# A change to a kernel

A Trainium2 kernel in raw Bass. Each change is traced through the code before it is run; then its result is given, and at the end why.

## The inputs

From the reference program:

~~~python
kernel_name = 'mk_flamingo_gated_d2_seqx_r8_7b5e3c'
~~~

The reference program's inputs, by name, type and shape:

~~~text
x: float32 [128, 64, 128]
ctx_1024: float32 [128, 64, 128]
g_xattn: float32 [2]
g_ffn: float32 [2]
L0_xattn_Wq: float32 [128, 128]
L0_xattn_bq: float32 [128]
L0_xattn_Wk: float32 [128, 128]
L0_xattn_bk: float32 [128]
L0_xattn_Wv: float32 [128, 128]
L0_xattn_bv: float32 [128]
L0_xattn_Wo: float32 [128, 128]
L0_xattn_bo: float32 [128]
L0_ffn_gate_weight: float32 [8, 128]
L0_ffn_W1: float32 [8, 128, 512]
L0_ffn_b1: float32 [8, 512]
L0_ffn_W2: float32 [8, 512, 128]
L0_ffn_b2: float32 [8, 128]
L0_ffn_Ws1: float32 [128, 512]
L0_ffn_bs1: float32 [512]
L0_ffn_Ws2: float32 [512, 128]
L0_ffn_bs2: float32 [128]
L1_xattn_Wq: float32 [128, 128]
L1_xattn_bq: float32 [128]
L1_xattn_Wk: float32 [128, 128]
L1_xattn_bk: float32 [128]
L1_xattn_Wv: float32 [128, 128]
L1_xattn_bv: float32 [128]
L1_xattn_Wo: float32 [128, 128]
L1_xattn_bo: float32 [128]
L1_ffn_gate_weight: float32 [32, 128]
L1_ffn_e_score_correction_bias: float32 [32]
L1_ffn_experts_gate_up: float32 [32, 128, 128]
L1_ffn_experts_down: float32 [32, 128, 64]
L1_ffn_shared_gate_w: float32 [128, 128]
L1_ffn_shared_up_w: float32 [128, 128]
L1_ffn_shared_down_w: float32 [128, 128]
~~~

## The kernel

This version passes the check below. Parts that the changes do not touch are left out, as marked.

~~~python
import concourse.bass as bass
from concourse import mybir
from contextlib import ExitStack
import math
F32 = mybir.dt.float32
F32R = mybir.dt.float32r
F16 = mybir.dt.float16
I32 = mybir.dt.int32
ALU = mybir.AluOpType
ACT = mybir.ActivationFunctionType
AX = mybir.AxisListType
NB, L, D = 128, 64, 128
T = NB * L
TG = 512
G = T // TG
TPG = TG // 128
# ... lines 17 to 31 left out
SCALE1 = 2.5
START = 1
SEMAPHORES = """
x_loaded0 x_loaded1 ctx_loaded0 ctx_loaded1 residual_loaded0 residual_loaded1 zeroed mean1 centred1 squared1 var1 log1 rstd1 normed1 mean2 centred2 squared2
var2 log2 rstd2 normed2 hi2 lo2 q_done k_done v_done q_out k_out v_out qk_hi qk_lo qk_stored
stacked0 stacked1 scored maxed shifted exped exped16 halved summed inverted v_scaled v_hi v_lo
exp_lo pv_done o_out projected x1_done x1_stored0 x1_stored1 routed logits_out scores_ready x_loaded
w_loaded0 w_loaded1 w_hi w_lo h_done gelu_done h_hi0 h_hi1 h_lo0 h_lo1 y_done0 y_done1 y_out0 y_out1
added0 added1 gates_loaded0 gates_loaded1 counted totalled stepped chosen gate_masks gates_stored
gate_products d_w_loaded d_c_loaded0 d_c_loaded1 d_mean d_centred d_squared d_var d_log d_rstd
# ... lines 42 to 48 stand in the diff
    if isinstance(n, int) and n <= START:
        return
# ... lines 51 to 56 stand in the diff
        lead(2 * r + 1, 1)
        lag(2 * r, 0)
        lead(2 * r + 2, 0)
        lag(2 * r + 1, 1)
    lead(G - 1, 1)
    lag(G - 2, 0)
    lag(G - 1, 1)
def attention(nc, sem, P, W, XH, XL, SC, xT, ctxT, scratch, x1_dram):
    with ExitStack() as ctx:
        def sb(name, shape, dt):
            return ctx.enter_context(nc.sbuf_tensor(name, shape, dt))
# ... lines 68 to 79 left out
        QM = sb("QM", [96, 2, QG, HQ, TG], F16)
# ... lines 81 to 103 left out
        qk_hi, qk_lo, qk_stored = sem("qk_hi"), sem("qk_lo"), sem("qk_stored")
        stacked = [sem("stacked0"), sem("stacked1")]
        scored, maxed, shifted = sem("scored"), sem("maxed"), sem("shifted")
        exped, exped16, halved, summed = sem("exped"), sem("exped16"), sem("halved"), sem("summed")
        inverted, v_scaled, v_hi, v_lo = sem("inverted"), sem("v_scaled"), sem("v_hi"), sem("v_lo")
        e_lo, pv_done, o_out = sem("exp_lo"), sem("pv_done"), sem("o_out")
        projected, x1_done = sem("projected"), sem("x1_done")
        x1_stored = [sem("x1_stored0"), sem("x1_stored1")]
        routed, logits_out = sem("routed"), sem("logits_out")
        STACK = 16 * (NVAR * HQ + NVAR)
# ... lines 114 to 121 stand in the diff
                before()
            for i in range(-1, 2):
                body(i, i % 2)
            with eng.Fori(1, (G - ahead) // 2) as r:
                body(2 * r, 0)
                body(2 * r + 1, 1)
            for i in range(G - ahead, G + 2):
                body(i, i % 2)
        def back(i, p, t, k):
            return (i, p, t - k) if t >= k else (i - 1, 1 - p, t - k + TPG)
        @block.sync
        def _(sp):
            def load_ctx(j, p):
                need(sp, v_done, START + (j - 1))
                nc.sync.dma_start(cg[:, p, :], ctxT[:, group(j)]).then_inc(c_loaded[p], 16)
            def load_x(j, p):
                need(sp, centred1, START + (j - 1))
                nc.sync.dma_start(xg[:, p, :], xT[:, group(j)]).then_inc(x_loaded[p], 16)
            def load_residual(j, p):
                need(sp, x1_stored[p], START + 8 * (j - p))
                nc.sync.dma_start(x1s[:, p, :], xT[:, group(j)]).then_inc(r_loaded[p], 16)
            def store(j, p):
                sp.wait_ge(centred2, START + j + 1)
                nc.sync.dma_start(x1_dram[:, group(j)], x1s[:, p, :]).then_inc(x1_stored[p], 16)
            def stack(j, p):
# ... lines 147 to 151 left out
                for var, half in enumerate((0, 1, 0)):
                    src = scratch[p, 0, half].rearrange("(g h d) t -> h d g t", g=QG, h=HQ)
                    for hh in range(HQ):
                        a = 32 * var + DH * hh
                        nc.sync.dma_start(QM[a:a + DH, p, :, hh, :], src[hh]).then_inc(stacked[p], 16)
                for var, half in enumerate((0, 0, 1)):
                    src = scratch[p, 1, half].rearrange("(g r) t -> r g t", g=QG)
                    nc.sync.dma_start(KS[32 * var:32 * var + 32, p, :, :], src).then_inc(stacked[p], 16)
            def body(i, p):
                if has(i + 3):
# ... lines 162 to 174 left out
            for p in range(2):
                sp.wait_ge(x1_stored[p], START + 8 * G)
        @block.gpsimd
        def _(pool):
            nc.gpsimd.memset(VH[:], 0.0).then_inc(zeroed, 1)
            nc.gpsimd.memset(VL[:], 0.0).then_inc(zeroed, 1)
            def halves(i, t):
                b, n = t % 2, TPG * i + t
                pool.wait_ge(exped, START + n + 1)
                need(pool, summed, START + (n - 1))
                nc.gpsimd.tensor_tensor(zh[:, b], ES[:, b, :, 0:L // 2], ES[:, b, :, L // 2:L],
                                        ALU.add).then_inc(halved, 1)
                pool.wait_ge(exped16, START + n + 1)
                need(pool, pv_done, START + (n - 1))
                nc.gpsimd.tensor_tensor(EL[:, b], ES[:, b], EH[:, b], ALU.subtract).then_inc(e_lo, 1)
            def x_low(j):
                pool.wait_ge(hi2, START + j + 1)
                nc.gpsimd.tensor_tensor(XL[:, group(j)], xn2[:], XH[:, group(j)].bitcast(F32),
                                        ALU.subtract).then_inc(lo2, 1)
            def body(i, p):
                for t in range(TPG):
                    if has(i):
                        halves(i, t)
                    if t == 3 and has(i - 2):
                        x_low(i - 2)
            groups(pool, body)
        def v_slot(V, b, u, a):
            flat = V[64 * u:64 * u + 64, b, 8 * a:8 * a + 8, :].rearrange("p h c -> p (h c)")
# ... lines 203 to 206 left out
        def _(dve):
            def centre1(j, p):
# ... lines 209 to 211 left out
                nc.vector.tensor_tensor(xc1[:], xg[:, p, :], BA, ALU.subtract).then_inc(centred1, 1)
            def norm1(j):
                dve.wait_ge(rstd1, START + j + 1)
                need(dve, q_done, START + j)
                nc.vector.tensor_tensor(xn1[:], xc1[:], sq1[:], ALU.mult).then_inc(normed1, 1)
            def split_qk(j, c):
# ... lines 218 to 221 left out
                nc.vector.tensor_tensor(qk16[:, c, 1], qk32[:, c, :], qk16[:, c, 0],
                                        ALU.subtract).then_inc(qk_lo, 1)
            def v_evac(j, p):
                dve.wait_ge(v_done, START + j + 1)
                need(dve, v_scaled, START + (TPG * j - TPG))
                nc.vector.tensor_tensor(v32[:, p], BA.rearrange("p (t c) -> p t c", t=TPG),
                                        W["bv0"][:].unsqueeze(1).to_broadcast([128, TPG, 128]),
                                        ALU.add).then_inc(v_out, 1)
            def soft(i, t):
# ... lines 231 to 233 left out
                nc.vector.tensor_reduce(mx[:, b], s, AX.X, ALU.max).then_inc(maxed, 1)
                dve.wait_ge(maxed, START + n + 1)
                nc.vector.tensor_tensor(s, s, mx[:, b].unsqueeze(2).to_broadcast([128, H, L]),
                                        ALU.subtract).then_inc(shifted, 1)
            def scale_v(j, p, t):
                b, n = t % 2, TPG * j + t
                dve.wait_ge(halved, START + n + 1)
                nc.vector.tensor_reduce(zz[:, b], zh[:, b], AX.X, ALU.add).then_inc(summed, 1)
# ... lines 242 to 245 left out
                nc.vector.tensor_tensor(vz[:, b].rearrange("p (h d) -> p h d", h=H),
                                        v32[:, p, t].rearrange("p (h d) -> p h d", h=H),
                                        rz[:, b].unsqueeze(2).to_broadcast([128, H, DH]),
                                        ALU.mult).then_inc(v_scaled, 1)
            def v_low(j, t):
                b, n = t % 2, TPG * j + t
                dve.wait_ge(v_hi, START + 4 * n + 4)
                for u in range(2):
                    for a in range(2):
                        nc.vector.tensor_tensor(v_slot(VL, b, u, a), v_from(u, b, a), v_slot(VH, b, u, a),
                                                ALU.subtract).then_inc(v_lo, 1)
            def x1(j, p):
                dve.wait_ge(projected, START + j + 1)
                dve.wait_ge(r_loaded[p], START + 8 * (j - p) + 16)
                nc.vector.scalar_tensor_tensor(out=x1s[:, p, :], in0=BC, scalar=W["bo0"][:, 0:1],
                                               in1=x1s[:, p, :], op0=ALU.add,
                                               op1=ALU.add).then_inc(x1_done, 1)
            def centre2(j, p):
                dve.wait_ge(mean2, START + j + 1)
                need(dve, squared2, START + j)
                nc.vector.tensor_tensor(xc2[:], x1s[:, p, :], BB, ALU.subtract).then_inc(centred2, 1)
            def norm2(j):
# ... lines 268 to 270 left out
                nc.vector.tensor_tensor(xn2[:], xc2[:], sq2[:], ALU.mult).then_inc(normed2, 1)
            def split2(j):
                dve.wait_ge(normed2, START + j + 1)
                nc.vector.tensor_copy(XH[:, group(j)], xn2[:]).then_inc(hi2, 1)
            def body(i, p):
# ... lines 276 to 300 left out
            def zero_stack():
                flat = QM[:].rearrange("p a b c d -> p (a b c d)").bitcast(I32)
                nc.vector.memset(flat, 0).then_inc(zeroed, 1)
            groups(dve, body, before=zero_stack)
        @block.scalar
        def _(act):
            def square(j, xc, sq, centred, squared, normed):
                act.wait_ge(centred, START + j + 1)
                need(act, normed, START + j)
                nc.scalar.activation(sq[:], xc[:], ACT.Square).then_inc(squared, 1)
            def rstd(j, bank, sq, var, log, rst):
# ... lines 312 to 338 left out
            def qk_evac(j, c):
                act.wait_ge(k_done if c else q_done, START + j + 1)
                need(act, qk_lo, START + (2 * j - 1 + c))
                nc.scalar.activation(qk32[:, c, :], BC if c else BA, ACT.Identity,
                                     bias=W["bk0" if c else "bq0"][:, 0:1]).then_inc(k_out if c else q_out, 1)
# ... lines 344 to 353 left out
            def body(i, p):
# ... lines 355 to 378 left out
        def _(pe):
# ... lines 380 to 382 left out
                nc.tensor.matmul(BA, W["mean"][:], xg[:, p, :], start=True, stop=True).then_inc(mean1, 1)
            def var_1(j):
                pe.wait_ge(squared1, START + j + 1)
                nc.tensor.matmul(BA, W["mean"][:], sq1[:], start=True, stop=True).then_inc(var1, 1)
# ... lines 387 to 389 left out
                nc.tensor.matmul(BB, W["mean"][:], x1s[:, p, :], start=True, stop=True).then_inc(mean2, 1)
            def var_2(j):
                pe.wait_ge(squared2, START + j + 1)
                nc.tensor.matmul(BB, W["mean"][:], sq2[:], start=True, stop=True).then_inc(var2, 1)
# ... lines 394 to 406 left out
            def score(i, p, t):
# ... lines 408 to 430 left out
            def project(j):
                pe.wait_ge(o_out, START + TPG * j + TPG)
                pe.wait_ge(k_out, START + (min(j + 3, G) if isinstance(j, int) else j + 3))
                need(pe, logits_out, START + j)
                out = BC.rearrange("p (t u l) -> p u t l", t=TPG, u=2)
                for u in range(2):
                    for a in range(2):
                        last = nc.tensor.matmul(out[:, u], W["wo0"][:, u, a, :], OS[:, :, a, :],
                                                start=(a == 0), stop=(a == 1))
                last.then_inc(projected, 1)
            def logits(j):
# ... lines 442 to 447 left out
            def body(i, p):
# ... lines 449 to 474 left out
def first_ffn(nc, sem, P, W, X, XH, XL, SC, experts, x1_dram, gate_dram):
    with ExitStack() as ctx:
        def sb(name, shape, dt):
            return ctx.enter_context(nc.sbuf_tensor(name, shape, dt))
        WR = sb("WR", [128, 2, RC0], F32)
# ... lines 480 to 505 left out
        flat = SC[:].rearrange("p e j -> p (e j)")
# ... lines 507 to 526 left out
            def _(act):
                act.wait_ge(scores_ready, START + 2)
                nc.scalar.activation(flat, flat, ACT.Exp).then_inc(scores_ready, 1)
            @block.sync
            def _(sp):
                nc.sync.dma_start(WR[:, 0], experts[0]).then_inc(w_loaded[0], 16)
                nc.sync.dma_start(WR[:, 1], experts[1]).then_inc(w_loaded[1], 16)
                nc.sync.dma_start(X[:], x1_dram).then_inc(x_loaded, 16)
# ... lines 535 to 558 left out
        def gelus(act, q, w, b, u, n):
            for c in range(FC):
# ... lines 561 to 563 left out
                nc.scalar.activation(HS[:, u, c, :], P[:, c, :], ACT.Gelu_apprx_tanh,
                                     bias=WR[:, w, WC0 + c:WC0 + c + 1]).then_inc(gelu_done, 1)
# ... lines 566 to 591 left out
        def add(pool, b, u, n):
# ... lines 593 to 612 left out
        with nc.Block() as block:
            @block.tensor
            def _(pe):
                pe.wait_ge(w_lo, START + 1)
                w1(pe, 0, 0, 0, 0, first=True)
                def ahead(b, u, n):
                    w1(pe, 0, 0, b, u)
                def here(b, u, n):
                    total(pe, 2 * b)
                    w2(pe, 0, u, n)
                    total(pe, 2 * b + 1)
                over_groups(pe, 0, ahead, here, lambda: w1(pe, 1, 1, 0, 0))
            @block.scalar
            def _(act):
                with act.Fori(0, HG) as r:
                    gelus(act, 0, 0, 2 * r, 0, r)
                    gelus(act, 0, 0, 2 * r + 1, 1, r)
            @block.gpsimd
            def _(pool):
                pool.wait_ge(x_loaded, START + 16)
                with pool.Fori(0, HG) as r:
                    add(pool, 2 * r, 0, r)
                    add(pool, 2 * r + 1, 1, r)
            @block.vector
            def _(dve):
# ... lines 638 to 655 left out
                def ahead(b, u, n):
# ... lines 657 to 666 left out
        on = HS[:, 0, 1, :]
        before = HS[:, 0, 2, :]
# ... lines 669 to 674 left out
        chosen, made, stored = sem("chosen"), sem("gate_masks"), sem("gates_stored")
# ... lines 676 to 678 left out
            def _(pool):
                nc.gpsimd.memset(GB[:, 0, 0:256], 1.0).then_inc(made, 1)
                pool.wait_ge(made, START + 1)
                nc.gpsimd.affine_select(out=TRI, in_=TRI, compare_op=ALU.is_gt, fill=0.0, base=0,
                                        pattern=[[1, 128]], channel_multiplier=-1).then_inc(made, 1)
                nc.gpsimd.affine_select(out=ident, in_=ident, compare_op=ALU.is_equal, fill=0.0, base=0,
                                        pattern=[[1, 128]], channel_multiplier=-1).then_inc(made, 1)
# ... lines 686 to 688 left out
                def step(instruction):
                    instruction.then_inc(chosen, 1)
                    n[0] += 1
                    dve.wait_ge(chosen, START + n[0])
# ... lines 693 to 722 left out
            def _(sp):
                sp.wait_ge(made, START + 5)
                nc.sync.dma_start(gate_dram.rearrange("(k e) (j p) -> (e j) k p", e=2, p=128),
                                  gt.rearrange("r (k p) -> r k p", k=4)).then_inc(stored, 16)
                sp.wait_ge(stored, START + 16)
# ... lines 728 to 751 left out
            def _(pe):
                def expert(q, w, kq, last):
                    over_groups(pe, q, lambda b, u, n: w1(pe, q, w, b, u), lambda b, u, n: w2(pe, w, u, n),
                                (lambda: None) if last else (lambda: w1(pe, q + 1, 1 - w, 0, 0)))
                over_experts(pe, expert)
            @block.scalar
            def _(act):
                def expert(q, w, kq, last):
                    act.wait_ge(w_loaded[w], START + 16 * kq + 16)
                    with act.Fori(0, HG) as r:
                        gelus(act, q, w, 2 * r, 0, HG * q + r)
                        gelus(act, q, w, 2 * r + 1, 1, HG * q + r)
                over_experts(act, expert)
            @block.gpsimd
            def _(pool):
                def expert(q, w, kq, last):
                    with pool.Fori(0, HG) as r:
                        add(pool, 2 * r, 0, HG * q + r)
                        add(pool, 2 * r + 1, 1, HG * q + r)
                over_experts(pool, expert)
            @block.vector
            def _(dve):
                split(dve, 1, 0, 0, HG)
                def expert(q, w, kq, last):
                    def last_ahead():
                        if not last:
                            split_weights(dve, q + 1, 1 - w, kq + w)
                            split(dve, q + 1, 0, 0, HG * q + HG)
                    over_groups(dve, q, lambda b, u, n: split(dve, q, b, u, n),
                                lambda b, u, n: gated(dve, w, u, n, False), last_ahead)
                over_experts(dve, expert)
def delay_weights(nc, sem, P, W, X, ctxT, ins, we_dram):
    with ExitStack() as ctx:
        def sb(name, shape, dt):
            return ctx.enter_context(nc.sbuf_tensor(name, shape, dt))
        cg = sb("d_cg", [128, 2, TG], F32)
        xc = sb("d_xc", [128, 2, TG], F32)
        sq = sb("d_sq", [128, 2, TG], F32)
        xn = sb("d_xn", [128, TG], F32)
# ... lines 791 to 807 left out
        mean, centred, squared, var = sem("d_mean"), sem("d_centred"), sem("d_squared"), sem("d_var")
        log, rstd, normed, summed, c_summed = sem("d_log"), sem("d_rstd"), sem("d_normed"), sem("d_summed"), sem("d_c_summed")
        multiplied, chain, exped, stored = sem("d_multiplied"), sem("d_chain"), sem("d_exped"), sem("d_stored")
        banks_mean = [P[:, 0, :], P[:, 1, :]]
        banks_var = [P[:, 2, :], P[:, 3, :]]
        with nc.Block() as block:
            @block.sync
            def _(sp):
# ... lines 816 to 821 left out
                with sp.Fori(0, G // 2) as r:
                    for p in range(2):
                        sp.wait_ge(c_summed, START + 2 * r)
                        nc.sync.dma_start(cg[:, p, :], ctxT[:, group(2 * r + p)]).then_inc(c_loaded[p], 16)
                sp.wait_ge(chain, START + 1)
                nc.sync.dma_start(we_dram, WE[:]).then_inc(stored, 16)
                sp.wait_ge(stored, START + 16)
            @block.tensor
            def _(pe):
                def lead(i, p):
                    need(pe, centred, START + (i - 1))
                    nc.tensor.matmul(banks_mean[p], W["mean"][:], X[:, group(i)],
                                     start=True, stop=True).then_inc(mean, 1)
                def lag(i, p):
                    pe.wait_ge(squared, START + i + 1)
                    nc.tensor.matmul(banks_var[p], W["mean"][:], sq[:, p, :],
                                     start=True, stop=True).then_inc(var, 1)
# ... lines 839 to 842 left out
                pe.wait_ge(summed, START + G)
                pe.wait_ge(c_summed, START + G)
# ... lines 845 to 847 left out
            def _(act):
                def lead(i, p):
                    act.wait_ge(centred, START + i + 1)
                    need(act, normed, START + (i - 1))
                    nc.scalar.activation(sq[:, p, :], xc[:, p, :], ACT.Square).then_inc(squared, 1)
                def lag(i, p):
                    act.wait_ge(var, START + i + 1)
                    nc.scalar.activation(sq[:, p, :], banks_var[p], ACT.Ln, bias=W["eps"][:, 0:1]).then_inc(log, 1)
                    act.wait_ge(log, START + i + 1)
                    nc.scalar.activation(sq[:, p, :], sq[:, p, :], ACT.Exp, scale=-0.5).then_inc(rstd, 1)
                nc.scalar.preload_act_table_set(TABLES)
                skewed(act, lead, lag)
                act.wait_ge(exped, START + 1)
                nc.scalar.activation(corr[:], corr[:], ACT.Exp, accum_out=total[:]).then_inc(exped, 1)
            @block.vector
            def _(dve):
                def lead(i, p):
                    dve.wait_ge(mean, START + i + 1)
                    need(dve, normed, START + (i - 1))
                    nc.vector.tensor_tensor(xc[:, p, :], X[:, group(i)], banks_mean[p],
                                            ALU.subtract).then_inc(centred, 1)
                def lag(i, p):
                    dve.wait_ge(rstd, START + i + 1)
                    need(dve, summed, START + (i))
                    nc.vector.tensor_tensor(xn[:], xc[:, p, :], sq[:, p, :], ALU.mult).then_inc(normed, 1)
# ... lines 873 to 876 left out
                    nc.vector.tensor_reduce(sc[:, bass.ds(i * NBG, NBG)], cg[:, p, :].rearrange("p (n l) -> p n l", l=L),
                                            AX.X, ALU.add).then_inc(c_summed, 1)
                    dve.wait_ge(normed, START + i + 1)
                    nc.vector.tensor_reduce(sx[:, bass.ds(i * NBG, NBG)], xn[:].rearrange("p (n l) -> p n l", l=L),
                                            AX.X, ALU.add).then_inc(summed, 1)
                skewed(dve, lead, lag)
                n = [0]
                steps = sem("d_steps")
                def step(instruction):
                    instruction.then_inc(steps, 1)
                    n[0] += 1
                    dve.wait_ge(steps, START + n[0])
# ... lines 889 to 891 left out
                step(nc.vector.tensor_tensor(W["bvo1"][:], P[:, 7, 0:1], bo[:], ALU.add))
                step(nc.vector.tensor_scalar(W["bvo1"][:], W["bvo1"][:], W["gx"][:, 1:2], None, ALU.mult))
# ... lines 894 to 902 left out
                nc.vector.tensor_scalar(corr[:], corr[:], peak[:], None, ALU.subtract).then_inc(exped, 1)
                dve.wait_ge(exped, START + 2)
# ... lines 905 to 911 left out
def delays_and_routes(nc, sem, P, W, X, XH, XL, WFH, WFL, ins, we_dram, c_dram):
    with ExitStack() as ctx:
        def sb(name, shape, dt):
            return ctx.enter_context(nc.sbuf_tensor(name, shape, dt))
        WRAW = sb("WRAW", [128, 2, 3 * 128], F32)
        cn = sb("cn", [128, 2, TPG, 128], F32)
        CM = sb("CM", [128, 2, TPG, 128], F32)
        ag = sb("ag", [128, TG], F32)
        xc = sb("e_xc", [128, 2, TG], F32)
        sq = sb("e_sq", [128, 2, TG], F32)
        xn = sb("e_xn", [128, TG], F32)
# ... lines 923 to 926 left out
        R = {n: sb("r_" + n, [128, TPG, k], F32) for n, k in {
            "exp": E1, "score": E1, "choice": E1, "group": NG1, "top": 8, "above": E1, "on": E1,
            "rank": E1, "count": 1, "pick_g": NG1, "pick_e": E1, "weight": E1, "sum": 1, "comb": E1, "idle": 1}.items()}
        ct = sb("ct", [E1, 2, TG], F32)
        w_loaded, raw_loaded = sem("e_w_loaded"), sem("e_raw_loaded")
        wf_hi, wf_lo, ready = sem("e_wf_hi"), sem("e_wf_lo"), sem("e_ready")
        with nc.Block() as block:
            @block.sync
            def _(sp):
                nc.sync.dma_start(gw[:], ins["gate1T"]).then_inc(w_loaded, 16)
                nc.sync.dma_start(biasB[:], ins["L1_ffn_e_score_correction_bias"].partition_broadcast(128)
                                  ).then_inc(w_loaded, 16)
                with sp.Fori(0, PAIRS) as r:
                    sp.wait_ge(wf_lo, START + r)
                    nc.sync.dma_start(WRAW[:, 0], ins["experts1"][:, r]).then_inc(raw_loaded, 16)
            @block.vector
            def _(dve):
# ... lines 944 to 949 left out
                with dve.Fori(0, PAIRS) as r:
# ... lines 951 to 953 left out
                    nc.vector.tensor_tensor(WFL[:, r], WRAW[:, 0], WFH[:, r].bitcast(F32),
                                            ALU.subtract).then_inc(wf_lo, 1)
                dve.wait_ge(ready, START + 5)
            @block.gpsimd
            def _(pool):
                made = sem("e_ident")
                nc.gpsimd.memset(ident[:], 1.0).then_inc(made, 1)
                pool.wait_ge(made, START + 1)
                nc.gpsimd.affine_select(out=ident[:], in_=ident[:], compare_op=ALU.is_equal, fill=0.0, base=0,
                                        pattern=[[1, 128]], channel_multiplier=-1).then_inc(made, 1)
                pool.wait_ge(made, START + 2)
        loaded = [sem("e_loaded0"), sem("e_loaded1")]
        agg, agg_out, projected, x3 = sem("e_agg"), sem("e_agg_out"), sem("e_projected"), sem("e_x3")
        mean, centred, squared, var = sem("e_mean"), sem("e_centred"), sem("e_squared"), sem("e_var")
        log, rstd, normed, hi, lo = sem("e_log"), sem("e_rstd"), sem("e_normed"), sem("e_hi"), sem("e_lo")
# ... lines 969 to 975 stand in the diff
        @block.sync
        def _(sp):
            we = we_dram.rearrange("n j -> (n j)")
            ctx_n = ins["ctxN"].rearrange("(g j p) d -> g p j d", j=TPG, p=128)
            def load(i, p):
                need(sp, agg, START + (i - 1))
                nc.sync.dma_start(cn[:, p], ctx_n[i]).then_inc(loaded[p], 16)
                for u in range(2):
                    at = we[bass.ds((i * NBG + u) * 2 * L + 1, 1)]
                    src = bass.AP(at.tensor, at.offset, [[1, L], [4 * L, TPG], [1, L]])
                    nc.sync.dma_start(CM[64 * u:64 * u + 64, p, :, 64 * u:64 * u + 64], src).then_inc(loaded[p], 16)
# ... lines 987 to 1069 stand in the diff
                    instruction.then_inc(steps, 1)
                    k[0] += 1
                    dve.wait_ge(steps, START + NSTEPS * i + k[0])
                flat = {x: R[x][:].rearrange("p t e -> p (t e)") for x in R}
                def top_mask(v, n, keep, pick, start):
                    above = flat["above"][:, 0:TPG * n].rearrange("p (t e) -> p t e", t=TPG)
                    on = flat["on"][:, 0:TPG * n].rearrange("p (t e) -> p t e", t=TPG)
                    rank = flat["rank"][:, 0:TPG * n].rearrange("p (t e) -> p t e", t=TPG)
                    nc.vector.memset(R["idle"][:], 0.0)
                    for t in range(TPG):
                        ins_ = nc.vector.max(R["top"][:, t, :], v[:, t, :])
                        if t < TPG - 1:
                            ins_.then_inc(steps, 1)
                            k[0] += 1
                    step(ins_)
                    least = R["top"][:, :, keep - 1:keep].to_broadcast([128, TPG, n])
                    nc.vector.tensor_tensor(on, v[:], least, ALU.is_equal).then_inc(steps, 1)
                    k[0] += 1
                    step(nc.vector.tensor_tensor(above, v[:], least, ALU.is_gt))
                    nc.vector.tensor_reduce(R["count"][:, :, 0], above, AX.X, ALU.add).then_inc(steps, 1)
                    k[0] += 1
                    step(nc.vector.tensor_tensor_scan(flat["rank"][:, 0:TPG * n],
                                                      start[:].rearrange("p t e -> p (t e)"),
                                                      flat["on"][:, 0:TPG * n], 0.0, ALU.mult, ALU.add))
                    step(nc.vector.tensor_tensor(rank, rank, R["count"][:].to_broadcast([128, TPG, n]), ALU.add))
                    step(nc.vector.scalar_tensor_tensor(out=flat["rank"][:, 0:TPG * n], in0=flat["rank"][:, 0:TPG * n],
                                                        scalar=float(keep), in1=flat["on"][:, 0:TPG * n],
# ... lines 1097 to 1103 stand in the diff
                step(nc.vector.tensor_reduce(flat["group"], flat["choice"].rearrange("p (g s) -> p g s", s=GS1),
                                             AX.X, ALU.max))
                top_mask(R["group"], NG1, TOPG1, R["pick_g"], seg[0])
                step(nc.vector.tensor_tensor(flat["choice"].rearrange("p (g s) -> p g s", s=GS1),
                                             flat["choice"].rearrange("p (g s) -> p g s", s=GS1),
                                             flat["pick_g"].unsqueeze(2).to_broadcast([128, TPG * NG1, GS1]),
                                             ALU.mult))
                top_mask(R["choice"], E1, TOPK1, R["pick_e"], seg[1])
                step(nc.vector.tensor_tensor(R["weight"][:], R["score"][:], R["pick_e"][:], ALU.mult))
                step(nc.vector.tensor_reduce(R["sum"][:, :, 0], R["weight"][:], AX.X, ALU.add))
                step(nc.vector.tensor_scalar(flat["sum"], flat["sum"], 1e-20, None, ALU.add))
                step(nc.vector.reciprocal(flat["sum"], flat["sum"]))
                step(nc.vector.tensor_scalar(flat["sum"], flat["sum"], SCALE1, None, ALU.mult))
                need(dve, turned, START + (i))
# ... lines 1118 to 1136 stand in the diff
            return ctx.enter_context(nc.sbuf_tensor(name, shape, dt))
        CQ = 4
        NC = (PAIRS - 1) // CQ
        CB = sb("CB", [128, 2, CQ, TG], F32)
        sg = sb("f_silu", [128, 2, TG], F32)
        au = sb("f_au", [128, 2, TG], F32)
        ac = sb("f_ac", [128, 2, TG], F32)
        hh = sb("f_hh", [128, 2, TG], F32R)
        hl = sb("f_hl", [128, 2, TG], F32R)
        o32 = sb("f_out", [128, 2, TG], F32)
        g_done, u_done, silu_done, gated = sem("f_g"), sem("f_u"), sem("f_silu_done"), sem("f_gated")
        weighted, hi, lo, summed = sem("f_weighted"), sem("f_hi"), sem("f_lo"), sem("f_summed")
        y_done, y_out = sem("f_y"), sem("f_y_out")
        c_loaded, stored = [sem("f_c0"), sem("f_c1")], [sem("f_stored0"), sem("f_stored1")]
        BG, BU, BY = [P[:, 0, :], P[:, 1, :]], [P[:, 2, :], P[:, 3, :]], [P[:, 4, :], P[:, 5, :]]
        N2 = 2 * PAIRS
        block = ctx.enter_context(nc.Block())
# ... lines 1154 to 1156 left out
        def _(sp):
            c_view = c_dram.rearrange("(k e) t -> k e t", e=2)
            def load(r, b, j):
                q = (NC * b + j) % 2
                n = NC * b + j - 2
                done = (n // NC) * (PAIRS - 1) + (n % NC + 1) * CQ
                if done > 0 or not isinstance(r, int):
                    need(sp, weighted, START + (2 * (PAIRS - 1) * r + done))
                for e in range(2):
                    src = c_view[CQ * j:CQ * j + CQ, e, group(2 * r + b)]
                    nc.sync.dma_start(CB[64 * e:64 * e + 64, q], src.partition_broadcast(64)
                                      ).then_inc(c_loaded[q], 16)
            def store(i, b, r):
                sp.wait_ge(y_out, START + i + 1)
                nc.sync.dma_start(out[:, group(i)], o32[:, b, :]).then_inc(stored[b], 16)
            def body(r):
                for b in range(2):
                    for j in range(NC):
                        load(r, b, j)
                    if b == 1:
                        store(2 * r, 0, r)
                    elif not isinstance(r, int):
                        store(2 * r - 1, 1, r)
# ... lines 1180 to 1183 left out
            for b in range(2):
                sp.wait_ge(stored[b], START + 8 * G)
        @block.tensor
        def _(pe):
# ... lines 1188 to 1198 left out
            def down(r, n):
# ... lines 1200 to 1203 left out
                pe.wait_ge(lo, START + N2 * r + n + 1)
# ... lines 1205 to 1208 left out
            def step(r, last):
                for n in range(N2):
                    if n + 2 < N2 or not last:
                        up(r, n + 2)
                    down(r, n)
# ... lines 1214 to 1220 left out
        def _(act):
            def body(r):
                for n in range(N2):
                    s = n % 2
                    act.wait_ge(g_done, START + N2 * r + n + 1)
                    if not (isinstance(r, int) and n < 2):
                        need(act, gated, START + (N2 * r + n - 1))
                    nc.scalar.activation(sg[:, s, :], BG[s], ACT.Silu).then_inc(silu_done, 1)
            body(0)
            with act.Fori(1, G // 2) as r:
                body(r)
        @block.gpsimd
        def _(pool):
            def body(r):
                m = 0
                for n in range(N2):
# ... lines 1237 to 1246 left out
                    nc.gpsimd.tensor_tensor(ac[:, s, :], au[:, s, :], CB[:, j % 2, k % CQ, :],
                                            ALU.mult).then_inc(weighted, 1)
# ... lines 1249 to 1252 left out
        def _(dve):
            def gate(r, n):
# ... lines 1255 to 1259 left out
                nc.vector.tensor_tensor(au[:, s, :], sg[:, s, :], BU[s], ALU.mult).then_inc(gated, 1)
            def split(r, n):
# ... lines 1262 to 1271 left out
                nc.vector.tensor_copy(hh[:, s, :], src[:, s, :]).then_inc(hi, 1)
                dve.wait_ge(hi, START + N2 * r + n + 1)
                nc.vector.tensor_tensor(hl[:, s, :], src[:, s, :], hh[:, s, :].bitcast(F32),
                                        ALU.subtract).then_inc(lo, 1)
            def result(r, b):
                i = 2 * r + b
                dve.wait_ge(summed, START + N2 * r + PAIRS * (b + 1))
                if not isinstance(r, int):
                    dve.wait_ge(stored[b], START + 16 * r)
                nc.vector.scalar_tensor_tensor(out=o32[:, b, :], in0=BY[b], scalar=W["gf"][:, 1:2],
                                               in1=X[:, group(i)], op0=ALU.mult, op1=ALU.add).then_inc(y_out, 1)
            def body(r):
                for n in range(N2):
                    gate(r, n)
                    if n:
                        split(r, n - 1)
                    if n == PAIRS + 3:
                        result(r, 0)
                split(r, N2 - 1)
                result(r, 1)
# ... lines 1292 to 1294 left out
def shared_constants(nc, semaphores, W, ins):
    def start(eng, k):
        for name in SEMAPHORES[k::5]:
            eng.sem_inc(semaphores[name], START)
    with ExitStack() as ctx:
        loaded = ctx.enter_context(nc.semaphore("const_loaded"))
        done = ctx.enter_context(nc.semaphore("const_done"))
        block = ctx.enter_context(nc.Block())
        dmas = []
        @block.sync
        def _(sp):
            def load(dst, src):
                nc.sync.dma_start(dst, src).then_inc(loaded, 16)
                dmas.append(1)
# ... lines 1309 to 1340 left out
        def _(pe):
            start(pe, 3)
        @block.gpsimd
        def _(pool):
            start(pool, 4)
        @block.scalar
        def _(act):
            start(act, 1)
            act.wait_ge(loaded, n_loaded)
            nc.scalar.activation(W["gx"][:], W["gx"][:], ACT.Tanh).then_inc(done, 1)
            nc.scalar.activation(W["gf"][:], W["gf"][:], ACT.Tanh).then_inc(done, 1)
def program(nc, ins, out, stop="all"):
    with ExitStack() as ctx:
        ctx.enter_context(nc.allow_low_precision(reason="operands split in halves"))
        semaphores = {name: ctx.enter_context(nc.semaphore(name)) for name in SEMAPHORES}
        sem = semaphores.__getitem__
        def sb(name, shape, dt):
            return ctx.enter_context(nc.sbuf_tensor(name, shape, dt))
        P = ctx.enter_context(nc.psum_tensor("P", [128, 8, TG], F32))
        W = {n: sb("w_" + n, s, F32) for n, s in {
            "wq0": [128, 128], "wk0": [128, 128], "wv0": [128, 128], "wo0": [128, 2, 2, 128],
            "gw0": [128, E0], "bq0": [128, 1], "bk0": [128, 1], "bo0": [128, 1], "bv0": [128, 128],
            "gx": [128, 2], "gf": [128, 2], "mean": [128, 128], "ones": [128, 128], "eps": [128, 1],
            "one_row": [128, TG], "wvo1": [128, 128], "bvo1": [128, 1],
        }.items()}
        XH = sb("XH", [128, T], F32R)
        XL = sb("XL", [128, T], F32R)
        SC = sb("SC", [128, E0, NT], F32)
# ... lines 1369 to 1376 left out
                def _(sp):
                    nc.sync.dma_start(out, x1_dram.ap()).then_inc(s, 16)
                    dbg = nc.dram_tensor("dbg_sc", [128, E0, NT], F32)
                    nc.sync.dma_start(dbg.ap(), SC[:]).then_inc(s, 16)
                    sp.wait_ge(s, 32)
            return
        gate_dram = nc.dram_tensor("gate_dram", [E0, T], F32)
        X = sb("X", [128, T], F32)
# ... lines 1385 to 1389 left out
                def _(sp):
                    nc.sync.dma_start(out, X[:]).then_inc(s, 16)
                    sp.wait_ge(s, 16)
# ... lines 1393 to 1403 left out
                def _(sp):
                    nc.sync.dma_start(out, X[:]).then_inc(s, 16)
                    dbg = nc.dram_tensor("dbg_a", [E1, T], F32)
                    nc.sync.dma_start(dbg.ap(), c_dram.ap()).then_inc(s, 16)
                    sp.wait_ge(s, 32)
# ... lines 1409 to 1452 left out
~~~

## The check

Each version is built for the chip and then run in the instruction-level simulator with its race detector on. The run must end, and the outputs must be finite and agree with the reference within bounds. A version can fail by a data race, a semaphore race, a deadlock, NaN or inf, wrong values, a read of memory that it has not written, or a refusal by the build. The simulator fills memory that was never written with NaN and refuses most reads of bytes that still belong to an earlier tile. The race detector takes semaphore waits and drains, with what follows from them, as order. Queue order serves between TensorE's matmuls and transposes, except in the row-tile case below; on another engine it does not order a compute instruction's write after an earlier compute instruction's read, whatever the distance. It also counts as data races, when nothing orders them, two engines on one PSUM bank and 32-partition quadrant, reads included; two matmuls from different row tiles of one tiling mode into one bank and quadrant; and two Pool instructions in which different Q7 cores both read or both write the same 16 partitions, the cores being counted from each operand's start partition. A wait on an engine's compute instruction covers its earlier compute instructions. Most reads of SBUF or PSUM bytes last written under another tensor's name are refused, padding included.

## Change 1, to the kernel above

~~~diff
--- before.py
+++ after.py
@@ -42,7 +42,7 @@
 d_normed d_summed d_c_summed d_multiplied d_chain d_exped d_stored d_steps e_w_loaded e_raw_loaded
 e_wf_hi e_wf_lo e_ready e_ident e_loaded0 e_loaded1 e_agg e_agg_out e_projected e_x3 e_mean
 e_centred e_squared e_var e_log e_rstd e_normed e_hi e_lo e_logits e_exped e_chosen e_turned
-e_turned_out e_stored0 e_stored1 e_steps f_g f_u f_silu_done f_gated f_weighted f_hi f_lo f_summed
+e_turned_out e_stored0 e_stored1 e_steps e_taken f_g f_u f_silu_done f_gated f_weighted f_hi f_lo f_summed
 f_y f_y_out f_c0 f_c1 f_stored0 f_stored1
 """.split()
 def need(eng, sem, n):
@@ -51,6 +51,8 @@
     eng.wait_ge(sem, n)
 def group(i):
     return bass.ds(i * TG, TG)
+def has(j):
+    return not isinstance(j, int) or 0 <= j < G
 def skewed(eng, lead, lag):
     lead(0, 0)
     with eng.Fori(0, G // 2 - 1) as r:
@@ -114,8 +116,6 @@
         S = [P[:, 0:2, :], P[:, 2:4, :]]
         BO, BA, BB, BC = P[:, 4, 0:128], P[:, 5, :], P[:, 6, :], P[:, 7, :]
         block = ctx.enter_context(nc.Block())
-        def has(j):
-            return not isinstance(j, int) or 0 <= j < G
         def groups(eng, body, ahead=2, before=None):
             body(-2, 0)
             if before:
@@ -969,7 +969,15 @@
         logits, exped, chosen, turned, turned_out = (sem("e_logits"), sem("e_exped"), sem("e_chosen"),
                                                      sem("e_turned"), sem("e_turned_out"))
         stored = [sem("e_stored0"), sem("e_stored1")]
-        steps = sem("e_steps")
+        steps, taken = sem("e_steps"), sem("e_taken")
+        def groups(eng, body, ahead=4):
+            for i in range(-ahead, 2):
+                body(i, i % 2)
+            with eng.Fori(1, (G - ahead) // 2) as r:
+                body(2 * r, 0)
+                body(2 * r + 1, 1)
+            for i in range(G - ahead, G + 2):
+                body(i, i % 2)
         BAG, BPR, BL, BTR = P[:, 0, :], P[:, 1, :], P[:, 6, 0:TPG * E1], P[0:E1, 7, :]
         banks_mean, banks_var = [P[:, 2, :], P[:, 3, :]], [P[:, 4, :], P[:, 5, :]]
         block = ctx.enter_context(nc.Block())
@@ -987,83 +995,117 @@
             def store(i, p):
                 sp.wait_ge(turned_out, START + i + 1)
                 nc.sync.dma_start(c_dram[:, group(i)], ct[:, p, :]).then_inc(stored[p], 16)
-            load(0, 0)
-            load(1, 1)
-            with sp.Fori(0, G // 2 - 1) as r:
-                for p in range(2):
-                    load(2 * r + 2 + p, p)
-                    store(2 * r + p, p)
-            store(G - 2, 0)
-            store(G - 1, 1)
+            def body(i, p):
+                if has(i + 5):
+                    load(i + 5, 1 - p)
+                if has(i - 1):
+                    store(i - 1, 1 - p)
+            groups(sp, body, 6)
             for p in range(2):
                 sp.wait_ge(stored[p], START + 8 * G)
         @block.tensor
         def _(pe):
-            def lead(i, p):
-                if isinstance(i, int):
-                    pe.wait_ge(loaded[p], START + 48 * (i // 2 + 1))
-                else:
-                    pe.wait_ge(loaded[p], START + 24 * (i - p) + 48)
-                need(pe, agg_out, START + (i))
+            def aggregate(j, p):
+                pe.wait_ge(loaded[p], START + 24 * (j - p) + 48)
+                need(pe, agg_out, START + j)
                 for t in range(TPG):
                     last = nc.tensor.matmul(BAG[:, 128 * t:128 * t + 128], cn[:, p, t, :], CM[:, p, t, :],
                                             start=True, stop=True)
                 last.then_inc(agg, 1)
-                pe.wait_ge(agg_out, START + i + 1)
-                need(pe, x3, START + (i))
+            def project(j):
+                pe.wait_ge(agg_out, START + j + 1)
+                need(pe, x3, START + j)
                 nc.tensor.matmul(BPR, W["wvo1"][:], ag[:], start=True, stop=True).then_inc(projected, 1)
-                pe.wait_ge(x3, START + i + 1)
-                need(pe, centred, START + (i - 1))
-                nc.tensor.matmul(banks_mean[p], W["mean"][:], X[:, group(i)], start=True, stop=True).then_inc(mean, 1)
-            def lag(i, p):
-                pe.wait_ge(squared, START + i + 1)
+            def mean_of(j, p):
+                pe.wait_ge(x3, START + j + 1)
+                need(pe, centred, START + (j - 1))
+                nc.tensor.matmul(banks_mean[p], W["mean"][:], X[:, group(j)], start=True, stop=True).then_inc(mean, 1)
+            def var_of(j, p):
+                pe.wait_ge(squared, START + j + 1)
                 nc.tensor.matmul(banks_var[p], W["mean"][:], sq[:, p, :], start=True, stop=True).then_inc(var, 1)
-                pe.wait_ge(normed, START + i + 1)
-                need(pe, exped, START + (i))
+            def route(j):
+                pe.wait_ge(normed, START + j + 1)
+                need(pe, exped, START + j)
                 for t in range(TPG):
                     last = nc.tensor.matmul(BL[:, E1 * t:E1 * t + E1], xn[:, 128 * t:128 * t + 128], gw[:],
                                             start=True, stop=True)
                 last.then_inc(logits, 1)
-                pe.wait_ge(chosen, START + i + 1)
-                need(pe, turned_out, START + (i))
+            def turn(j):
+                pe.wait_ge(chosen, START + j + 1)
+                need(pe, turned_out, START + j)
                 for t in range(TPG):
                     last = nc.tensor.transpose(BTR[:, 128 * t:128 * t + 128], R["comb"][:, t, :], ident[:])
                 last.then_inc(turned, 1)
+            def body(i, p):
+                if has(i + 4):
+                    aggregate(i + 4, p)
+                if has(i + 3):
+                    mean_of(i + 3, 1 - p)
+                if has(i + 4):
+                    project(i + 4)
+                if has(i + 2):
+                    var_of(i + 2, p)
+                if has(i + 1):
+                    route(i + 1)
+                if has(i - 1):
+                    turn(i - 1)
             pe.wait_ge(w_loaded, START + 32)
-            skewed(pe, lead, lag)
+            groups(pe, body)
         @block.scalar
         def _(act):
-            def lead(i, p):
-                act.wait_ge(agg, START + i + 1)
-                need(act, projected, START + (i))
-                nc.scalar.activation(ag[:], BAG, ACT.Copy).then_inc(agg_out, 1)
-                act.wait_ge(centred, START + i + 1)
-                need(act, normed, START + (i - 1))
-                nc.scalar.activation(sq[:, p, :], xc[:, p, :], ACT.Square).then_inc(squared, 1)
-            def lag(i, p):
-                act.wait_ge(var, START + i + 1)
-                nc.scalar.activation(sq[:, p, :], banks_var[p], ACT.Ln, bias=W["eps"][:, 0:1]).then_inc(log, 1)
-                act.wait_ge(log, START + i + 1)
-                nc.scalar.activation(sq[:, p, :], sq[:, p, :], ACT.Exp, scale=-0.5).then_inc(rstd, 1)
-                act.wait_ge(logits, START + i + 1)
-                need(act, chosen, START + (i))
-                nc.scalar.activation(R["exp"][:].rearrange("p t e -> p (t e)"), BL, ACT.Exp,
-                                     scale=-1.0).then_inc(exped, 1)
-                act.wait_ge(turned, START + i + 1)
-                if not isinstance(i, int) or i >= 2:
-                    act.wait_ge(stored[p], START + 8 * (i - p))
-                nc.scalar.activation(ct[:, p, :], BTR, ACT.Copy).then_inc(turned_out, 1)
+            def body(i, p):
+                j = i + 4
+                if has(j):
+                    act.wait_ge(agg, START + j + 1)
+                    need(act, projected, START + j)
+                    nc.scalar.activation(ag[:], BAG, ACT.Copy).then_inc(agg_out, 1)
+                j = i + 2
+                if has(j):
+                    act.wait_ge(centred, START + j + 1)
+                    need(act, normed, START + (j - 1))
+                    nc.scalar.activation(sq[:, p, :], xc[:, p, :], ACT.Square).then_inc(squared, 1)
+                    act.wait_ge(var, START + j + 1)
+                    nc.scalar.activation(sq[:, p, :], banks_var[p], ACT.Ln, bias=W["eps"][:, 0:1]).then_inc(log, 1)
+                    act.wait_ge(log, START + j + 1)
+                    nc.scalar.activation(sq[:, p, :], sq[:, p, :], ACT.Exp, scale=-0.5).then_inc(rstd, 1)
+                j = i + 1
+                if has(j):
+                    act.wait_ge(logits, START + j + 1)
+                    need(act, taken, START + j)
+                    nc.scalar.activation(R["exp"][:].rearrange("p t e -> p (t e)"), BL, ACT.Exp,
+                                         scale=-1.0).then_inc(exped, 1)
+                j = i - 1
+                if has(j):
+                    act.wait_ge(turned, START + j + 1)
+                    need(act, stored[1 - p], START + 8 * (j - (1 - p)))
+                    nc.scalar.activation(ct[:, 1 - p, :], BTR, ACT.Copy).then_inc(turned_out, 1)
             nc.scalar.preload_act_table_set(TABLES)
-            skewed(act, lead, lag)
+            groups(act, body)
+        @block.gpsimd
+        def _(pool):
+            def body(i, p):
+                if has(i + 1):
+                    pool.wait_ge(hi, START + i + 2)
+                    nc.gpsimd.tensor_tensor(XL[:, group(i + 1)], xn[:], XH[:, group(i + 1)].bitcast(F32),
+                                            ALU.subtract).then_inc(lo, 1)
+            groups(pool, body)
         @block.vector
         def _(dve):
-            def lead(i, p):
-                dve.wait_ge(projected, START + i + 1)
-                nc.vector.scalar_tensor_tensor(out=X[:, group(i)], in0=BPR, scalar=W["bvo1"][:, 0:1],
-                                               in1=X[:, group(i)], op0=ALU.add, op1=ALU.add).then_inc(x3, 1)
-                dve.wait_ge(mean, START + i + 1)
-                need(dve, normed, START + (i - 1))
-                nc.vector.tensor_tensor(xc[:, p, :], X[:, group(i)], banks_mean[p], ALU.subtract).then_inc(centred, 1)
+            def attend(j):
+                dve.wait_ge(projected, START + j + 1)
+                nc.vector.scalar_tensor_tensor(out=X[:, group(j)], in0=BPR, scalar=W["bvo1"][:, 0:1],
+                                               in1=X[:, group(j)], op0=ALU.add, op1=ALU.add).then_inc(x3, 1)
+            def centre(j, p):
+                dve.wait_ge(mean, START + j + 1)
+                need(dve, normed, START + (j - 1))
+                nc.vector.tensor_tensor(xc[:, p, :], X[:, group(j)], banks_mean[p], ALU.subtract).then_inc(centred, 1)
+            def norm(j, p):
+                dve.wait_ge(rstd, START + j + 1)
+                need(dve, logits, START + j)
+                need(dve, lo, START + j)
+                nc.vector.tensor_tensor(xn[:], xc[:, p, :], sq[:, p, :], ALU.mult).then_inc(normed, 1)
+                dve.wait_ge(normed, START + j + 1)
+                nc.vector.tensor_copy(XH[:, group(j)], xn[:]).then_inc(hi, 1)
             def route(i):
                 k = [0]
                 def step(instruction):
@@ -1097,7 +1139,8 @@
                                                         op0=ALU.is_le, op1=ALU.mult))
                     step(nc.vector.tensor_tensor(pick[:], rank, above, ALU.add))
                 dve.wait_ge(exped, START + i + 1)
-                step(nc.vector.tensor_scalar(flat["score"], flat["exp"], 1.0, None, ALU.add))
+                nc.vector.tensor_scalar(flat["score"], flat["exp"], 1.0, None, ALU.add).then_inc(taken, 1)
+                dve.wait_ge(taken, START + i + 1)
                 step(nc.vector.reciprocal(flat["score"], flat["score"]))
                 step(nc.vector.tensor_tensor(R["choice"][:], R["score"][:],
                                              biasB[:].unsqueeze(1).to_broadcast([128, TPG, E1]), ALU.add))
@@ -1118,19 +1161,17 @@
                 nc.vector.tensor_tensor(R["comb"][:], R["weight"][:], R["sum"][:].to_broadcast([128, TPG, E1]),
                                         ALU.mult).then_inc(chosen, 1)
                 assert k[0] == NSTEPS, k[0]
-            NSTEPS = 32
-            def lag(i, p):
-                dve.wait_ge(rstd, START + i + 1)
-                need(dve, logits, START + (i))
-                need(dve, lo, START + (i))
-                nc.vector.tensor_tensor(xn[:], xc[:, p, :], sq[:, p, :], ALU.mult).then_inc(normed, 1)
-                dve.wait_ge(normed, START + i + 1)
-                nc.vector.tensor_copy(XH[:, group(i)], xn[:]).then_inc(hi, 1)
-                dve.wait_ge(hi, START + i + 1)
-                nc.vector.tensor_tensor(XL[:, group(i)], xn[:], XH[:, group(i)].bitcast(F32),
-                                        ALU.subtract).then_inc(lo, 1)
-                route(i)
-            skewed(dve, lead, lag)
+            NSTEPS = 31
+            def body(i, p):
+                if has(i + 3):
+                    attend(i + 3)
+                if has(i + 2):
+                    centre(i + 2, p)
+                if has(i + 1):
+                    norm(i + 1, 1 - p)
+                if has(i):
+                    route(i)
+            groups(dve, body)
 def second_ffn(nc, sem, P, W, X, XH, XL, WFH, WFL, c_dram, out):
     with ExitStack() as ctx:
         def sb(name, shape, dt):
~~~

### Trace

1. The diff in order.
 - `SEMAPHORES` gains `e_taken`.
 - `has` moves from `attention` to module level.
 - `delays_and_routes` gains its own `groups`, default `ahead=4`.
 - Sync body: `load(i + 5, 1 - p)` and `store(i - 1, 1 - p)`, with `ahead` 6.
 - PE: `lead`/`lag` split into aggregate, mean_of, project, var_of, route and turn. Banks are 0 (BAG), 1 (BPR), 2-3 (mean), 4-5 (var), 6 (BL) and 7 (BTR).
 - Scalar: same instructions at offsets +4, +2, +1, -1. The `exp` write is guarded by `taken` instead of `chosen`.
 - Pool: now computes `XL` and increments `lo`.
 - Vector: attend, centre, norm, route. The first route step increments `taken`. `NSTEPS` goes from 32 to 31.

2. Trip ranges. G = 8192/512 = 16. With ahead 4: i = -4..1, then r = 1..5 giving 2..11, then 12..17. With ahead 6: -6..1, r = 1..4 giving 2..9, then 10..17. Inside the loops `has` is always true. The largest indices are i+4 = 15 on PE and i+5 = 14 on sync, and the smallest i-1 is 1. Every group 0..15 occurs once in each function. Nothing is out of bounds.

3. Slot parity. `load(i + 5, 1 - p)`: at i = -5, p = 1, so load(0, 0); at i = 10, load(15, 1). mean_of(i+3) and norm(i+1) take 1-p; aggregate(i+4), var_of(i+2) and centre(i+2) take p. The scalar `ct` slot for j = i-1 is 1-p, the same as the store. All match j mod 2.

4. Semaphores of the DMAs. load(j) waits `agg` START+j-1, meaning aggregate(j-2) has finished, so slot p is free. Three DMAs give 48; PE waits START+24(j-p)+48: j=0 gives 48, j=2 gives 96, j=15 gives 384. Load j+2 is issued only after PE passed its wait for j, so increments do not mix. For `stored[p]`, scalar waits START+8(j-p): j=2 gives 16, j=15 gives 112. Store j+2 needs `turned_out` j+2, which needed store j complete. Final 8·16 = 128 is eight stores per slot.

5. Step count. `top_mask`: 4 max, on and above 2, count and scan 2, rank add, stt, pick, which is 11; two calls make 22. The others were score, reciprocal, choice, group, choice mult, weight, sum, add, reciprocal, scale: 10. That totals 32, and without score 31. `assert k[0] == NSTEPS` holds and each trip's base START+31i is right.

6. Can the earlier `exp` write, no longer held by `chosen`, overwrite data in use? Every reader of `exp` in `route` is the score line, which increments `taken`. Scalar waits `taken` START+j before writing group j. The reader waits `exped` START+i+1. That buffer is ordered.

7. Losing `chosen` also removes a path ordering Vector's own `comb` read of `weight` and `sum` before the next trip's writes. Vector queue order does not serve. However, the new trip executes `dve.wait_ge(taken, START + i + 1)` on a compute instruction issued after `comb`, and a wait on an engine's compute instruction covers its earlier compute instructions. `weight` is written many waits later. `score` itself is overwritten before that wait, but its last reader, the `weight` product, was a waited step. Closed.

8. `xn`. norm(j) writes it. Readers of j-1 are PE route (covered by `logits` START+j), Pool (by `lo` START+j) and Vector's own copy to `XH`. Is the copy's read ordered, with `hi` no longer waited on Vector? Pool's `lo` for j-1 came after `hi` START+j, so `lo` carries it. Pool waits START+i+2 = START+j+1, thus sees `xn` and `XH` of j.

9. Pool operands: `XL`, `xn`, `XH` are SBUF, all from partition 0 over 128 partitions, so each Q7 core keeps its own share. The Trainium skill (GPSIMD Engine Reference) bars PSUM; none is touched. The groups written are disjoint.

10. `xc` and `sq`. centre(j) waits `normed` START+j-1, which is norm(j-2), itself after `rstd` and thus after Square of that slot. Square(j) waits the same count; PE's read of the older `sq` ended before `var` was waited. Ln waits `var`, Exp waits `log`.

11. PSUM. BAG: write j after `agg_out` START+j. BPR: after `x3` START+j. mean bank p: last reader centre(j-2), count j-1. var bank p: `squared` j+1 follows Ln(j-2) on scalar. BL: `exped` START+j. BTR: `turned_out` START+j. The skill's PSUM page asks for guarding by bank and quadrant; each bank has one writer and one reading engine, both guarded. `ag` is rewritten after `projected` START+j.

12. `X`: attend(j) alone writes group j; mean_of waits `x3` j+1 and centre waits `mean`, which covers Vector's own earlier write. `comb` is written after `turned` START+i.

13. Deadlock, body i. PE mean_of(i+3) needs x3(i+3) from Vector body i, which needs project(i+3) from PE body i-1. Square(i+2) needs centred(i+2), from mean of PE body i-1. PE route(i+1) needs norm(i+1) in Vector body i, fed by rstd from scalar body i-1, logits(i) from PE i-1 and lo(i) from Pool. Scalar Exp(i+1) needs taken(i), at the start of Vector route(i), fed by exped(i) from scalar i-1. Vector's `comb`(i) needs turn(i-1), PE's last in body i, needing chosen(i-1) and turned_out(i-2). No cycle within a body. Sync's load(i+5) needs aggregate(i+3) of PE body i-1, whose scalar predecessors need stores already issued. Start: aggregate(0), project(0), then mean_of(0) after x3(0); project(1) waits x3 of 0 only. At the tail each guard drops together.

14. `e_taken` is in the list started by the `[k::5]` slices, before these blocks. The printed list has about 142 names, below the 256 on the core, of which some are reserved. `attention` still finds `has` at module level.

15. No fault is found. The riskiest access is norm's rewrite of `xn` while Pool and the `XH` copy read it; `need(dve, lo, START + j)` closes it. Next comes the reuse of `weight`, closed by the `taken` wait. The forecast is a pass.

Verdict before the run: it passes the check (chance of passing: 90 in 100).

### Result

The version passed the check.

## Why change 1 passed

A near version failed with a data race:

~~~text
RaceCondition: Single-core race (core 0)
WRITE(cn) without proper synchronization with prior op WRITE(cn) that updates e_loaded0 to 17, but this WRITE only waited on e_loaded0 >= 0. Both are SDMA packets (numbered per (queue, engine) ring, over the whole run, in the order their producers registered them): prior is packets on HWDGE queue of SP (qSPDynamicHW) engines 0,1,2,3,4,5,6,7,8,9,10,11,12,13,14,15 (#531 on engine 0); current is packets on HWDGE queue of SP (qSPDynamicHW) engines 0,1,2,3,4,5,6,7,8,9,10,11,12,13,14,15 (#534 on engine 0): same ring (engine 0), but no packet from #531 up to (not including) #534 carries DMB or WB, an [cut]
[cut]
~~~

From that version to this one:

~~~diff
--- before.py
+++ after.py
@@ -1001,5 +1001,4 @@
                 if has(i - 1):
                     store(i - 1, 1 - p)
-            load(0, 0)
             groups(sp, body, 6)
             for p in range(2):
~~~

The place where this could most easily have broken is the filling of `cn` slot 0. The new `groups(sp, body, 6)` starts at i = -6. At i = -5, p = 1, `load(i + 5, 1 - p)` is load(0, 0), the only load of group 0. Nothing stands before the call.

The near version kept an explicit `load(0, 0)` there, so group 0 was loaded twice. For j = 0, `need(sp, agg, START + (i - 1))` asks for 0, and the code's `need` returns at once when an integer is at most START = 1. The second write of `cn` therefore waited for nothing. The message fits: the earlier write raises `e_loaded0` to 17 = 1 + 16, and the later one "only waited on e_loaded0 >= 0". The three packet numbers from #531 to #534 fit the three DMAs of one load.

The deciding rule is the DMA page's, and the message agrees: two DMA writes of the same bytes on one queue are not ordered by it, and a wait on a completion semaphore orders them.

In the passing version slot 0 is next written by load(2, 0). That waits `agg` >= START + 1, which follows PE's `loaded` wait of 49 and its reading of slot 0.

On a chip. No chip run of this version is shown, and a pass in the simulator leaves that open.

The trace in hindsight. Step 2 decided it: "Every group 0..15 occurs once in each function", with step 4 giving the reuse order of the slots. The trace did not single out the start of the sync queue as the risk; step 15 named `xn` and `weight` instead, and both of those closures hold.

One phrase is false if read literally, in step 13: "project(1) waits x3 of 0 only". It also executes `pe.wait_ge(agg_out, START + j + 1)`, here 3, the copy of group 1; the start still proceeds. The recounts hold: 32 less 1 gives 31 steps, 142 semaphore names, final store count 128. The pass settles the deadlock question for the simulator.

To carry over. When a hand-written prologue is folded into a loop helper with guarded early trips, list every load the queue issues for each group: a leftover prologue load repeats a DMA write at an index where the reuse guard returns without waiting.
